# Dilated 7x7 window attention, then 5x5 neighbourhood attention, on image batches

A Trainium2 kernel in raw Bass, and a series of changes to it. Each change is traced through the code, then its result is given.

The first phase walks 64 units: ScalarE gathers tokens from `xs`, TensorE projects, scores and weighs them, VectorE subtracts the softmax's maxima and normalises the weighed values, ScalarE computes its exponentials, GpSimd adds the residual into `xs`, and SP stores each image pair to `x1_dram`. The second phase walks eight heads and a draining iteration: SP loads pixels with halo rows, ScalarE normalises them into `xh`, and VectorE and GpSimd write products of shifted tiles into small rings. TensorE sums those tiles in PSUM with identity matmuls, and ScalarE copies the score sums to `sc`. VectorE, GpSimd, TensorE and ScalarE follow step lists made by `plan` there, and all engines are ordered by counting semaphores. The phases share `arena`, so `raw` lies over the first pair of `xs`, and `sc[1]` holds early raw pixels.

## The inputs

The reference program's inputs, by name, type and shape:

~~~text
x: float32 [16, 64, 56, 56]
L0_conv_bn_gamma: float32 [64]
L0_conv_bn_beta: float32 [64]
L0_conv_bn_mean: float32 [64]
L0_conv_bn_var: float32 [64]
L0_conv_qk_w: float32 [128, 64]
L0_conv_v_w: float32 [64, 64]
L1_conv_w_out: float32 [64, 64]
L1_conv_b_out: float32 [64]
~~~

## The kernel

This version passes the check below. Parts that the changes do not touch are left out, as marked.

~~~python
from contextlib import ExitStack
import concourse.bass as bass
from concourse import mybir
F32 = mybir.dt.float32
ALU = mybir.AluOpType
ACT = mybir.ActivationFunctionType
AX_X = mybir.AxisListType.X
P = 128
B, C, H, W = 16, 64, 56, 56
HW = H * W
BP = B // 2
BANK = 512
WS = 7
NI = H // WS
S = WS * WS
SP = 64
ELT = 4 * S
UT = 2 * ELT
HEADS_R = 8
UNITS = BP * NI
VW = 48
ATT_SCALE = 16 ** -0.5
BN_EPS = 1e-6
GN_EPS = 1e-5
CHUNKS = 7
STATS_UNIT = 6
STATS_OF = [range(CHUNKS + (BP - 1) * CHUNKS * q // (4 * STATS_UNIT), CHUNKS + (BP - 1) * CHUNKS * (q + 1) // (4 * STATS_UNIT))
            for q in range(4 * STATS_UNIT)]
PEEL = STATS_UNIT + 1
PAIRS_OF_TURN = [slice(0, 1), slice(1, BP), slice(0, BP)]
KS = 5
R = 2
RG = 8
GR = H // RG
HR = GR + 2 * R
WP = W + 2 * R
HALO = HR * WP
RAW = HR * W
PIX = GR * W
LH = 8
HD = C // LH
NK = KS * KS
CH = HD // 2
TILE = CH * (GR + R) * (W + R)
HALF_PLANE = [(0, 0), (0, 1), (0, 2)] + [(dy, dx) for dy in (1, 2) for dx in range(-2, 3)]
ALL_SHIFTS = [(dy, dx) for dy in range(-2, 3) for dx in range(-2, 3)]
def slot_of(dy, dx):
    return (dy + R) * KS + dx + R
def region(dy, dx):
    rows = GR + dy
    c0 = min(R, R - dx)
    return R - dy, rows, c0, W + abs(dx)
def segments(rows, cols):
    if rows * cols <= BANK:
        return [(0, rows)]
    half = (rows + 1) // 2
    return [(0, half), (half, rows)]
SLOTS = {"dve": 2, "pool": 3}
S_TILES = len(HALF_PLANE)
MAX_PARTS, SUB_PARTS = 4, KS
SOFT_STEPS = 2 * MAX_PARTS + SUB_PARTS + 1
RATES = {"dve": (1.04, 130.0), "pool": (2.15, 150.0), "pe": (1.67, 0.0), "act": (0.85, 250.0)}
SOFT_SAME = 4
GROUP = 4
SOFT_RUN = 1
SCORES_TO = 130e3
LATE_PIXELS = 6e3
def tile_columns(task):
    if task[0] == "s":
        _, rows, _, cols = region(*HALF_PLANE[task[1]])
        return CH * rows * cols
    return CH * PIX
def span(eng, columns, instructions=1):
    return columns * RATES[eng][0] + instructions * RATES[eng][1]
def plan(scores, values, soft_first=SOFT_STEPS, soft_last=0, norm_first=False, group=GROUP, scores_to=SCORES_TO,
         soft_run=SOFT_RUN):
    s = [("s", t, a) for t0 in range(0, S_TILES, 2) for a in range(2)
         for t in range(t0, min(t0 + 2, S_TILES))] if scores else []
    v = [list(range(NK)), list(range(NK))] if values else [[], []]
    n_s = len(s)
    free = {"dve": 0.0, "pool": 0.0, "pe": 0.0, "act": 0.0}
    used_up = {"dve": [], "pool": []}
    flying = []
    unsummed = [NK, NK]
    unscored = [2] * S_TILES
    copied = {}
    steps = []
    norms = [(1e3, (2, 1))] if norm_first else []
    softs = [(0.0, (1, m)) for m in range(soft_first, SOFT_STEPS)]
    exps = {"todo": min(SUB_PARTS, max(0, MAX_PARTS + SUB_PARTS - soft_first)), "end": 0.0, "run": 0}
    def act(ready, length, step):
        start = max(free["act"], ready)
        free["act"] = start + length
        steps.append((start, len(steps), step))
        return free["act"]
    def sum_until(time):
        while flying and min(flying)[0] <= time:
            end, who, task, columns = min(flying)
            flying.remove(min(flying))
# ... lines 100 to 103 left out
            used_up[who].append(free["pe"])
            steps.append((end, len(steps), (who, task)))
            if task[0] == "s":
                unscored[task[1]] -= 1
            if task[0] == "s" and not unscored[task[1]]:
                copied[task[1]] = act(free["pe"], 2 * span("act", PIX), ("copy", task[1]))
                if task[1] == S_TILES - 1:
                    softs.extend((copied[task[1]], (0, m)) for m in range(soft_last))
            if task[0] == "v":
                unsummed[task[1]] -= len(task[2])
                if not unsummed[task[1]]:
                    if task[1] == 0 or not scores:
                        norms.append((free["pe"], (1, task[1])))
                    if scores:
                        act(end, CH * span("act", RAW) + span("act", CH * PIX), ("pixels", task[1]))
    def vector_step(time, wait):
        if norms and (norms[0][0] <= time + 300 or wait):
            ready, step = norms.pop(0)
            start = max(time, ready)
            steps.append((start, len(steps), ("norm", step)))
            free["dve"] = start + span("dve", CH * PIX)
            return True
        if not softs or (exps["run"] >= soft_run and not wait):
            return False
        ready, (offset, m) = softs[0]
        if m >= MAX_PARTS + SUB_PARTS:
            ready = max(ready, exps["end"])
        if ready > time + 300 and not wait:
            return False
        softs.pop(0)
        exps["run"] += 1
        start = max(time, ready)
        steps.append((start, len(steps), ("soft", (offset, m))))
        sub = MAX_PARTS <= m < MAX_PARTS + SUB_PARTS
        free["dve"] = start + span("dve", KS * PIX if sub else 6 * PIX if m == SOFT_STEPS - 1 else NK * PIX // MAX_PARTS)
        if sub:
            exps["end"] = act(free["dve"], span("act", KS * PIX), ("exp", (offset, m - MAX_PARTS)))
            exps["todo"] -= offset
        return True
    while s or v[0] or v[1]:
        start = {}
        for w in ("dve", "pool"):
            n = len(used_up[w]) + sum(f[1] == w for f in flying)
            start[w] = free[w] if n < SLOTS[w] else \
                max(free[w], used_up[w][n - SLOTS[w]] if n - SLOTS[w] < len(used_up[w]) else float("inf"))
        who = "dve" if start["dve"] <= start["pool"] else "pool"
        time = start[who]
        if flying and min(flying)[0] <= time:
            sum_until(min(flying)[0])
            continue
        if who == "dve" and vector_step(time, False):
            continue
        half = 0 if v[0] else 1
        can_v = v[half] and exps["todo"] <= 0 and not any(n == (2, 1) for _, n in norms) and \
            (half == 0 or not (unsummed[0] or norms))
        can_s = s and (s[0][2] == 0 or time >= LATE_PIXELS or not norm_first)
        due = (n_s - len(s)) * scores_to < n_s * time
        if can_s and (due or not can_v):
            task = s.pop(0) + (who == "dve",)
            columns = tile_columns(task)
            length = span(who, columns)
            if who == "dve":
                columns //= 2
                length += span(who, columns)
        elif can_v:
            n = group if who == "dve" else 1
            task = ("v", half, tuple(v[half][:n]))
            v[half] = v[half][n:]
            columns = CH * PIX
            length = (2 * len(task[2]) - 1) * span(who, columns)
        else:
            if who == "dve" and not flying and vector_step(time, True):
                continue
            free[who] = time + 200
            continue
        if who == "dve":
            exps["run"] = 0
        free[who] = time + length
        flying.append((time + length, who, task, columns))
    sum_until(float("inf"))
    while vector_step(free["dve"], True):
        pass
    return [step for _, _, step in sorted(steps)]
ONLY_S = plan(True, False, soft_last=SOFT_SAME)
SECOND = plan(True, True, soft_first=SOFT_SAME, soft_last=SOFT_SAME, soft_run=2)
FULL = plan(True, True, soft_first=SOFT_SAME, soft_last=SOFT_SAME, norm_first=True)
LAST = plan(True, True, soft_first=SOFT_SAME, soft_last=SOFT_STEPS, norm_first=True, scores_to=67.5e3, group=2)
ONLY_V = plan(False, True, norm_first=True, group=3)
PLANS = [ONLY_S, SECOND] + [FULL] * (LH - 3) + [LAST, ONLY_V]
# ... lines 193 to 205 left out
def tiles_before(j, who):
    return before(j, lambda steps: count(steps, who))
# ... lines 208 to 215 left out
def build(nc, x, bn_gamma, bn_beta, bn_mean, bn_var, qk_w, v_w, w_out, b_out, out):
    x1_flat = nc.dram_tensor("x1_dram", (1, 2 * C * BP * HW + 2 * R * W), F32).ap()
    x1_dram = x1_flat[0:1, R * W:R * W + 2 * C * BP * HW].rearrange("o (p bp n) -> p (o bp) n", p=2 * C, bp=BP)
    attn_dram = nc.dram_tensor("attn_dram", (2, C, BP, RG, PIX), F32).ap()
# ... lines 220 to 222 left out
    with ExitStack() as ctx:
        def sem(name):
            return ctx.enter_context(nc.semaphore(name))
        consts = ctx.enter_context(nc.sbuf_tensor("consts", [P, 2400], F32))
        arena = ctx.enter_context(nc.sbuf_tensor("arena", [P, 50400], F32))
        PS = ctx.enter_context(nc.psum_tensor("PS", [P, 8, BANK], F32))
# ... lines 229 to 233 left out
        def room(n):
            used[1] += n
            assert used[1] <= 50400, used[1]
            return arena[:, used[1] - n:used[1]]
# ... lines 238 to 245 left out
        bn_inv, bn_off = const(1), const(1)
        chunk_stats = const(UNITS * 6)
        mean_var = const(BP * 2).rearrange("p (b s) -> p b s", s=2)
        g_mean, g_dev, g_std = const(BP), const(BP), const(BP)
# ... lines 250 to 257 left out
        t_scale, t_bias, t_tmp = const(BP), const(BP), const(BP)
        xs = room(BP * HW).rearrange("p (b n) -> p b n", b=BP)
        tok = [room(UT) for _ in range(2)]
        qk_sb = [[room(UT + SP) for _ in range(2)] for _ in range(2)]
        v_ch = [room(2 * 4 * SP).rearrange("p (e r s) -> p e r s", e=2, r=4) for _ in range(2)]
        k_bd = [room(2 * HEADS_R * S).rearrange("p (r h s) -> p r h s", r=2, h=HEADS_R) for _ in range(4)]
        v_bd = [[room(16 * VW).rearrange("p (g n) -> p g n", n=VW) for _ in range(2)] for _ in range(2)]
        probs = [room(HEADS_R * SP).rearrange("p (h s) -> p h s", s=SP) for _ in range(4)]
        row_max = [room(HEADS_R) for _ in range(2)]
        probs_T = [room(4 * P).rearrange("p (j n) -> p j n", j=4) for _ in range(2)]
        rden = [room(HEADS_R) for _ in range(2)]
        o_tok = [room(2 * 2 * 2 * C).rearrange("p (e u b c) -> p e u b c", b=2, e=2, u=2) for _ in range(2)]
        res = [room(UT) for _ in range(2)]
        used[1] = 0
        raw = room(CH * RAW)
        smax, lsum = room(PIX), room(PIX)
        lden = [room(PIX)]
        xh, sc = [], []
        for _ in range(2):
            xh.append(room(HD * HALO).rearrange("p (c h w) -> p c h w", c=HD, h=HR))
            sc.append(room(NK * PIX).rearrange("p (k n) -> p k n", k=NK))
            if len(sc) == 1:
                room(-used[1] % HW % 128)
                early_pairs = used[1] // HW
        raw_first = [raw] + [sc[1].rearrange("p k n -> p (k n)")[:, n * CH * RAW:(n + 1) * CH * RAW] for n in range(3)]
        dve_ring = [room(TILE) for _ in range(SLOTS["dve"])]
        dve_extra = [room(CH * PIX) for _ in range(2)]
        pool_ring = [room(TILE) for _ in range(SLOTS["pool"])]
        lden.append(room(PIX))
        o_loc = room(CH * PIX).rearrange("p (c n) -> p c n", c=CH)
        used[1] = 0
        x1_in = [room(HW) for _ in range(BP)]
        at_in = [room(HW) for _ in range(BP)]
        x_loaded = [sem(f"x_loaded{i}") for i in range(BP)]
        par_loaded = sem("par_loaded")
# ... lines 293 to 318 left out
        ot_done = sem("ot_done")
        x1_stats = sem("x1_stats")
        res_ready = sem("res_ready")
        added = sem("added")
        pair_ready = sem("pair_ready")
        sel_done = sem("sel_done")
        row_par_ready = sem("row_par_ready")
        no_rows_ready = sem("no_rows_ready")
        edges_stored = sem("edges_stored")
        pads_zeroed = sem("pads_zeroed")
        x1_stored = sem("x1_stored")
        raw_first_loaded = [sem(f"raw_first_loaded{n}") for n in range(4)]
        raw_loaded = [sem("raw_loaded0"), sem("raw_loaded1")]
        scaled = sem("scaled")
        xh_ready = sem("xh_ready")
        dprod = sem("dprod")
        dprod_used = sem("dprod_used")
        pprod = sem("pprod")
        pprod_used = sem("pprod_used")
        dlink = sem("dlink")
        sc_copied = sem("sc_copied")
# ... lines 340 to 352 left out
        def unit_pixels(u):
            off = (u // NI) * HW + (u % NI) * W
            first = arena[:, off:off + 1] if isinstance(u, int) else arena[:, bass.ds(off, 1)]
            return bass.AP(first.tensor, first.offset, [list(first.ap[0]), [1, NI], [NI * W, WS], [NI, WS]])
        def of_pair(t, u):
            return t[:, u // NI:u // NI + 1] if isinstance(u, int) else t[:, bass.ds(u // NI, 1)]
        def residue(buf, e, r):
            return buf[:, e * ELT + r:e * ELT + r + 4 * (SP - 1) + 1:4]
        def units(eng, unit, peel=1):
            for u in range(peel):
                unit(u, u % 2, u == 0, False)
            with eng.Fori(0, (UNITS - 1 - peel) // 2) as i:
                unit(peel + 2 * i, peel % 2, False, False)
                unit(peel + 1 + 2 * i, 1 - peel % 2, False, False)
            for u in range(peel + (UNITS - 1 - peel) // 2 * 2, UNITS):
                unit(u, u % 2, False, u == UNITS - 1)
        def heads(eng, iteration, looped=LH - 4):
            iteration(0, 0, True, False, PLANS[0])
            iteration(1, 1, True, True, PLANS[1])
            with eng.Fori(0, looped // 2) as i:
                iteration(2 + 2 * i, 0, True, True, FULL)
                iteration(3 + 2 * i, 1, True, True, FULL)
            for j in range(2 + looped, LH):
                iteration(j, j % 2, True, True, PLANS[j])
            iteration(LH, 0, False, True, PLANS[LH])
        def multiply(eng, task, jp, buf):
            if task[0] == "s":
                _, t, a, _ = task
                dy, dx = HALF_PLANE[t]
                r0, rows, c0, cols = region(dy, dx)
                X = xh[jp][:, a * CH:(a + 1) * CH]
                tile = buf[:, 0:CH * rows * cols].rearrange("p (c h w) -> p c h w", c=CH, h=rows)
                return [(tile, X[:, :, r0:r0 + rows, c0:c0 + cols],
                         X[:, :, r0 + dy:r0 + dy + rows, c0 + dx:c0 + dx + cols])]
            _, half, ks = task
            X = xh[1 - jp][:, half * CH:(half + 1) * CH]
            ops = []
            for m, k in enumerate(ks):
                dst = dve_extra[m % 2] if m else buf[:, 0:CH * PIX]
                dy, dx = ALL_SHIFTS[k]
                weight = sc[1 - jp][:, k, :].rearrange("p (h w) -> p h w", w=W)
# ... lines 394 to 416 left out
        def _(sp):
# ... lines 418 to 422 left out
                sp.dma_start(w_nat[2][rows, rows], v_w).then_inc(par_loaded, 16)
                sp.dma_start(w_nat[3][rows, rows], w_out).then_inc(par_loaded, 16)
                for n, v in enumerate((bn_gamma, bn_beta, bn_mean, bn_var, b_out)):
                    sp.dma_start(par[rows, n:n + 1], v.rearrange("(c o) -> c o", o=1)).then_inc(par_loaded, 16)
            for bp in range(1, BP):
                sp.dma_start(xs[:, bp, :], x_rows[:, bp, :]).then_inc(x_loaded[bp], 16)
            sp.wait_ge(no_rows_ready, 1)
            sp.dma_start(x1_flat[0:1, 0:R * W], no_rows[0:1, :]).then_inc(edges_stored, 16)
            sp.dma_start(x1_flat[0:1, R * W + 2 * C * BP * HW:], no_rows[0:1, :]).then_inc(edges_stored, 16)
            for bp in range(BP):
                sp.wait_ge(added, NI * (bp + 1))
                sp.dma_start(x1_dram[:, bp, :], xs[:, bp, :]).then_inc(x1_stored, 16)
            sp.wait_ge(x1_stored, 16 * BP)
            sp.wait_ge(edges_stored, 32)
            def load_half(j, a):
                early = isinstance(j, int) and j < 2
                buf = (raw_first[2 * j + a] if early else raw).rearrange("p (c n) -> p c n", c=CH)
                loaded = raw_first_loaded[2 * j + a] if early else raw_loaded[a]
                for b2 in range(2):
                    off = b2 * C * BP * HW + (j * HD + a * CH) * BP * HW
                    at = x1_flat[0:1, off:off + 1] if isinstance(j, int) else x1_flat[0:1, bass.ds(off, 1)]
                    src = bass.AP(at.tensor, at.offset, [[PIX, C], [BP * HW, CH], [1, RAW]])
                    sp.dma_start(buf[b2 * C:(b2 + 1) * C], src).then_inc(loaded, 16)
            def store_half(j, a):
                for b2 in range(2):
                    c0 = j * HD + a * CH
                    dst = attn_dram[b2, c0:c0 + CH] if isinstance(j, int) else attn_dram[b2, bass.ds(c0, CH)]
                    sp.dma_start(dst.rearrange("c bp rg n -> (bp rg) c n"),
                                 o_loc[b2 * C:(b2 + 1) * C]).then_inc(o_stored, 16)
            for j in range(2):
                for a in range(2):
                    if (j, a) == (0, 1):
                        sp.wait_ge(x1_stats, UNITS)
                    load_half(j, a)
            def reload_x1(bp):
                sp.dma_start(x1_in[bp], x1_dram[:, bp, :]).then_inc(x1_reloaded[bp], 16)
            def iteration(j, jp, do_s, do_v, steps):
                if isinstance(j, int) and j == LH:
                    sp.wait_ge(dprod, tiles_before(LH, "dve"))
                    sp.wait_ge(pprod, tiles_before(LH, "pool"))
                    sp.wait_ge(out_norm, 2 * (LH - 1))
                    sp.wait_ge(lden_done, LH)
                    for bp in range(early_pairs):
                        reload_x1(bp)
                for a in range(2):
                    if do_s and do_v and not (isinstance(j, int) and j + 1 >= LH):
                        sp.wait_ge(xh_ready, 2 * (j + 1) + a)
                        load_half(j + 1, a)
                    if do_v:
                        sp.wait_ge(out_norm, 2 * (j - 1) + a + 1)
                        store_half(j - 1, a)
            heads(sp, iteration)
            sp.wait_ge(o_stored, 16 * 4 * LH)
            for bp in range(BP):
                if bp >= early_pairs:
# ... lines 478 to 484 left out
        def _(pool):
# ... lines 486 to 546 left out
            def unit(u, up, first, last):
                for k in range(4):
                    if k % 2 == 0:
                        pool.wait_ge(proj_copied, 3 * u + k // 2 + 1)
                    if not first:
                        pool.wait_ge(s_done, 4 * u + k - 3)
                    expand_keys(k, up)
                    if k == 1 and not (isinstance(u, int) and u < 2):
                        add_residual(u - 2, up)
            units(pool, unit, peel=2)
            add_residual(UNITS - 2, 0)
            add_residual(UNITS - 1, 1)
            pool.wait_ge(x1_stored, 16 * BP)
            pool.wait_ge(x1_stats, UNITS)
            for q in xh:
                nc.gpsimd.memset(q[:, :, :, 0:R], 0.0)
                i = nc.gpsimd.memset(q[:, :, :, R + W:WP], 0.0)
            i.then_inc(pads_zeroed, 1)
            pool.wait_ge(pads_zeroed, 1)
            def iteration(j, jp, do_s, do_v, steps):
                n = 0
                seen = set()
                for who, task in steps:
                    if who != "pool":
                        continue
                    await_operands(pool, j, task, seen)
                    if not (isinstance(j, int) and j == 0 and n < SLOTS["pool"]):
                        pool.wait_ge(pprod_used, slot_free(j, n, "pool"))
                    (o, a, b), = multiply(pool, task, jp, pool_ring[n % SLOTS["pool"]])
                    nc.gpsimd.tensor_tensor(o, a, b, ALU.mult).then_inc(pprod, 1)
                    n += 1
            heads(pool, iteration)
        @block.scalar
        def _(act):
# ... lines 581 to 590 left out
            def gather(u, up):
                nc.scalar.activation(tok[up].rearrange("p (i a c) -> p i a c", i=NI, a=WS), unit_pixels(u),
                                     ACT.Identity, bias=of_pair(t_bias, u), scale=of_pair(t_scale, u)
                                     ).then_inc(tok_ready, 1)
# ... lines 595 to 597 left out
            def copy_v(u, up):
                act.wait_ge(proj_done, 3 * u + 3)
                nc.scalar.activation(v_ch[up][:, :, :, 0:S], PS[:, 0, 0:UT].rearrange("p (e s r) -> p e r s", e=2, r=4),
                                     ACT.Relu).then_inc(proj_copied, 1)
            def place_values(u, up, e):
                act.wait_ge(vtr_done, u + 1)
                groups = PS[:, 1, e * 2 * P:(e + 1) * 2 * P].rearrange("p (g n) -> p g n", n=16)
                for h in range(2):
                    rows = slice(h * SP, h * SP + S)
                    i = nc.scalar.activation(v_bd[up][e][rows, :, h * 16:h * 16 + 16], groups[rows], ACT.Copy)
                i.then_inc(vbd_ready, 1)
            def exponentials(n, k):
                act.wait_ge(sub_done, n + 1)
                nc.scalar.activation(probs[k][:, :, 0:S], probs[k][:, :, 0:S], ACT.Exp,
                                     scale=ATT_SCALE).then_inc(exp_done, 1)
            def copy_transposed(n, k, ready=True):
                act.wait_ge(pt_done, n + 1)
                if not (isinstance(n, int) and n < 2):
                    act.wait_ge(pv_done, n - 1)
                nc.scalar.activation(probs_T[k % 2].rearrange("p j n -> p (j n)"), PS[:, 4 + k % 2, :],
                                     ACT.Copy).then_inc(pt_copied, 1)
            gather(0, 0)
            for b2 in range(2):
                copy_qk(0, 0, b2)
            copy_v(0, 0)
            def unit(u, up, first, last):
                for k in range(4):
                    n = 4 * u + k
                    if not (first and k == 0):
                        copy_transposed(n - 1, (k - 1) % 4)
                    exponentials(n, k)
                    if k < 2:
                        place_values(u, up, k)
                    if not last:
                        if k == 0:
                            gather(u + 1, 1 - up)
                        elif k < 3:
                            copy_qk(u + 1, 1 - up, k - 1)
                        else:
                            copy_v(u + 1, 1 - up)
                if isinstance(u, int) and u == STATS_UNIT:
                    group_roots(1)
                    nc.scalar.preload_act_table(ACT.Exp)
                    act.wait_ge(affine_ready, 2)
            units(act, unit, peel=PEEL)
            copy_transposed(4 * UNITS - 1, 3)
            group_roots(2)
            nc.scalar.preload_act_table(ACT.Exp)
            act.wait_ge(row_par_ready, 1)
            def param(n, c):
                return row_par[:, n * C + c:n * C + c + 1] if isinstance(c, int) else \
                    row_par[:, bass.ds(n * C + c, 1)]
            def normalise_half(j, jp, a):
                if isinstance(j, int) and j < 2:
                    act.wait_ge(raw_first_loaded[2 * j + a], 32)
                else:
                    act.wait_ge(raw_loaded[a], 32 * (j - 1))
                buf = (raw_first[2 * j + a] if isinstance(j, int) and j < 2 else raw).rearrange("p (c n) -> p c n", c=CH)
                for c in range(CH):
                    chan = j * HD + a * CH + c
                    i = nc.scalar.activation(xh[jp][:, a * CH + c, :, R:R + W],
                                             buf[:, c, :].rearrange("p (h w) -> p h w", w=W),
                                             ACT.Identity, bias=param(1, chan), scale=param(0, chan))
                i.then_inc(scaled, 1)
                act.wait_ge(scaled, 2 * j + a + 1)
                for n, h in enumerate((0, R + GR)):
                    rows = xh[jp][:, a * CH:(a + 1) * CH, h:h + R, R:R + W]
                    i = nc.scalar.activation(rows, rows, ACT.Copy, scale=edge[:, n:n + 1])
                i.then_inc(xh_ready, 1)
            def copy_scores(j, jp, t, steps):
                await_sums(act, j, steps, lambda task: task[:2] == ("s", t))
                dy, dx = HALF_PLANE[t]
                r0, rows, c0, cols = region(dy, dx)
                segs = segments(rows, cols)
                for sy, sx, py, px in {(dy, dx, 0, 0), (-dy, -dx, -dy, -dx)}:
                    top, left = R + py - r0, R + px - c0
                    dst = sc[jp][:, slot_of(sy, sx), :].rearrange("p (h w) -> p h w", w=W)
                    for s, (a, b) in enumerate(segs):
                        lo, hi = max(a, top), min(b, top + GR)
                        if lo >= hi:
                            continue
                        src = PS[:, 2 * (t % 2) + s, 0:(b - a) * cols].rearrange("p (h w) -> p h w", w=cols)
                        i = nc.scalar.activation(dst[:, lo - top:hi - top], src[:, lo - a:hi - a, left:left + W],
                                                 ACT.Copy)
                i.then_inc(sc_copied, 1)
            def iteration(j, jp, do_s, do_v, steps):
                if not do_s:
                    return
                if isinstance(j, int) and j == 0:
                    for head in range(2):
                        for a in range(2):
                            normalise_half(head, head, a)
                else:
                    act.wait_ge(dprod, tiles_before(j, "dve"))
                    act.wait_ge(pprod, tiles_before(j, "pool"))
                for kind, task in steps:
                    if kind == "copy":
                        copy_scores(j, jp, task, steps)
                    elif kind == "exp":
                        offset, m = task
                        act.wait_ge(lsub_done, SUB_PARTS * (j - offset) + m + 1)
                        v = sc[(jp + offset) % 2][:, m * KS:(m + 1) * KS, :].rearrange("p k n -> p (k n)")
                        nc.scalar.activation(v, v, ACT.Exp).then_inc(lexp_done, 1)
                    elif kind == "pixels" and not (isinstance(j, int) and j + 1 >= LH):
                        await_products(act, j, steps, task)
                        normalise_half(j + 1, 1 - jp, task)
            heads(act, iteration)
        @block.vector
        def _(dve):
# ... lines 707 to 789 left out
            def order_tokens(u, up):
# ... lines 791 to 793 left out
                for e in range(2):
                    src = PS[:, 7, e * 2 * P:(e + 1) * 2 * P].rearrange("p (h r s) -> p h r s", h=2, r=2)[:, :, :, 0:S]
                    dst = res[up][:, e * ELT:(e + 1) * ELT].rearrange("p (s r h) -> p h r s", r=2, h=2)
                    nc.vector.tensor_copy(dst, src).then_inc(res_ready, 1)
            def unit(u, up, first, last):
                for k in range(4):
                    n = 4 * u + k
                    subtract_max(n, k)
                    if not (first and k < 2):
                        normalise(n - 2, (k - 2) % 4, up if k >= 2 else 1 - up)
                    if k == 3 and not first:
                        order_tokens(u - 1, 1 - up)
                    if k == 3 and not (isinstance(u, int) and u < 3):
                        unit_stats(u - 3)
                    if isinstance(u, int) and u < STATS_UNIT:
                        step(stats(STATS_OF[n]))
                    if isinstance(u, int) and u == STATS_UNIT and k >= 1:
                        i = group_stats(k - 1, 1, CHUNKS)
                        if k == 3:
                            affine(group_stats(3, 1, CHUNKS), PAIRS_OF_TURN[1])
            def unit_stats(u):
                s = chunk_stats[:, 6 * u:6 * u + 6] if isinstance(u, int) else chunk_stats[:, bass.ds(6 * u, 6)]
                nc.vector.bn_stats(s, unit_pixels(u)).then_inc(x1_stats, 1)
            units(dve, unit, peel=PEEL)
            normalise(4 * UNITS - 2, 2, 1)
            normalise(4 * UNITS - 1, 3, 1)
            order_tokens(UNITS - 1, 1)
            for u in range(UNITS - 3, UNITS):
                dve.wait_ge(added, u + 1)
                unit_stats(u)
            dve.wait_ge(x1_stats, UNITS)
            for stage in range(4):
                i = group_stats(stage, 2, NI)
# ... lines 827 to 838 left out
            def softmax_step(j, jp, m):
# ... lines 840 to 864 left out
                nc.vector.reciprocal(lden[jp], lsum).then_inc(lden_done, 1)
            def iteration(j, jp, do_s, do_v, steps):
                n, done = 0, tiles_before(j, "dve")
                linked = before(j, links)
                seen = set()
                for who, task in steps:
                    if who == "norm":
                        offset, half = task
                        dve.wait_ge(lden_done, j - offset + 1)
                        if offset == 1:
                            await_sums(dve, j, steps, lambda t: t[:2] == ("v", half))
                        else:
                            dve.wait_ge(dprod_used, tiles_before(j, "dve"))
                            dve.wait_ge(pprod_used, tiles_before(j, "pool"))
                        norm_half(j - offset, (jp + offset) % 2, half)
                    if who == "soft":
                        offset, m = task
                        softmax_step(j - offset, (jp + offset) % 2, m)
                    if who != "dve":
                        continue
                    await_operands(dve, j, task, seen)
                    if not (isinstance(j, int) and j == 0 and n < SLOTS["dve"]):
                        dve.wait_ge(dprod_used, slot_free(j, n, "dve"))
                    buf = dve_ring[n % SLOTS["dve"]]
                    ops = multiply(dve, task, jp, buf)
                    if task[0] == "s":
                        _, rows, _, cols = region(*HALF_PLANE[task[1]])
                        w = CH // 2 * rows * cols
                        nc.vector.tensor_tensor(*ops[0], ALU.mult).then_inc(dlink, 1)
                        linked += 1
                        dve.wait_ge(dlink, linked)
                        nc.vector.tensor_tensor(buf[:, 0:w], buf[:, 0:w], buf[:, w:2 * w], ALU.add).then_inc(dprod, 1)
                    elif len(ops) == 1:
                        nc.vector.tensor_tensor(*ops[0], ALU.mult).then_inc(dprod, 1)
                    else:
                        total = buf[:, 0:CH * PIX]
                        nc.vector.tensor_tensor(*ops[0], ALU.mult).then_inc(dlink, 1)
                        dve.wait_ge(dprod, done + n)
                        nc.vector.tensor_tensor(*ops[1], ALU.mult).then_inc(dlink, 1)
                        linked += 2
                        summed = linked
                        for m in range(1, len(ops)):
                            if m + 1 < len(ops):
                                if m > 1:
                                    dve.wait_ge(dlink, summed)
                                nc.vector.tensor_tensor(*ops[m + 1], ALU.mult).then_inc(dlink, 1)
                                linked += 1
                            dve.wait_ge(dlink, summed)
                            i = nc.vector.tensor_tensor(total, total, dve_extra[m % 2], ALU.add)
                            if m + 1 < len(ops):
                                i.then_inc(dlink, 1)
                                linked += 1
                                summed = linked
                            else:
                                i.then_inc(dprod, 1)
                    n += 1
# ... lines 921 to 930 left out
        def _(pe):
# ... lines 932 to 936 left out
            def pair_means(turn, k):
                pe.wait_ge(gn_in, 2 * turn + k + 1)
                nc.tensor.matmul(PS[:, 1, 0:BP], pair_mean, t_tmp, start=True, stop=True).then_inc(gn_out, 1)
            pe.wait_ge(wT_ready, 2)
            for k in range(2):
                pair_means(0, k)
            def project_qk(u, up, b2):
                if b2 == 0:
                    pe.wait_ge(tok_ready, u + 1)
                if not (isinstance(u, int) and u == 0 and b2 == 0):
                    pe.wait_ge(proj_copied, 3 * u + b2)
                nc.tensor.matmul(PS[:, 0, 0:UT], wqk_T[b2], tok[up], start=True, stop=True).then_inc(proj_done, 1)
            def project_v(u, up):
                pe.wait_ge(proj_copied, 3 * u + 2)
                nc.tensor.matmul(PS[:, 0, 0:UT], wv_T, tok[up], start=True, stop=True).then_inc(proj_done, 1)
            def transpose_v(u, up):
                pe.wait_ge(proj_copied, 3 * u + 3)
                if not (isinstance(u, int) and u == 0):
                    pe.wait_ge(vbd_ready, 2 * u)
                for e in range(2):
                    for r in range(2):
                        i = nc.tensor.transpose(PS[:, 1, (2 * e + r) * P:(2 * e + r + 1) * P],
                                                v_ch[up][:, e, 2 * r:2 * r + 2, :].rearrange("p r s -> p (r s)"), ident)
                i.then_inc(vtr_done, 1)
            def scores(n, k, up):
                b2, e = k // 2, k % 2
                pe.wait_ge(kbd_ready, n + 1)
                if not (isinstance(n, int) and n < 2):
                    pe.wait_ge(sub_done, n - 1)
                for r in range(2):
                    dst = PS[r * SP:(r + 1) * SP, 2 + k % 2, :].rearrange("p (h s) -> p h s", s=SP)[:, :, 0:S]
                    i = nc.tensor.matmul(dst, residue(qk_sb[up][b2], e, r), k_bd[k][:, r], start=True, stop=True)
                i.then_inc(s_done, 1)
            def transpose_probs(n, k):
                pe.wait_ge(exp_done, n + 1)
                if not (isinstance(n, int) and n < 2):
                    pe.wait_ge(pt_copied, n - 1)
                for j in range(4):
                    i = nc.tensor.transpose(PS[:, 4 + k % 2, j * P:(j + 1) * P],
                                            probs[k][:, 2 * j:2 * j + 2, :].rearrange("p h s -> p (h s)"), ident)
                i.then_inc(pt_done, 1)
            def weigh_values(n, k, up, vbd):
# ... lines 979 to 983 left out
                for j in range(4):
                    g = b2 * 4 + j
                    i = nc.tensor.matmul(PS[:, 6, 2 * VW * j:2 * VW * (j + 1)], probs_T[k % 2][:, j, :],
                                         v_bd[up][e][:, g:g + 9:8, :], start=True, stop=True)
                i.then_inc(pv_done, 1)
            def transpose_output(u, up):
# ... lines 990 to 992 left out
                for e in range(2):
                    for h in range(2):
                        q = 2 * e + h
                        i = nc.tensor.transpose(PS[:, 7, q * P:(q + 1) * P], o_tok[up][:, e, h].rearrange("p b c -> p (b c)"), ident)
                i.then_inc(ot_done, 1)
            for b2 in range(2):
                project_qk(0, 0, b2)
            project_v(0, 0)
            def unit(u, up, first, last):
                for k in range(4):
                    n = 4 * u + k
                    scores(n, k, up)
                    if k == 0:
                        transpose_v(u, up)
                    if not (first and k == 0):
                        transpose_probs(n - 1, (k - 1) % 4)
                    if not (first and k < 2):
                        m = (k - 2) % 4
                        weigh_values(n - 2, m, up if k >= 2 else 1 - up,
                                     2 * u + m % 2 + 1 - (0 if k >= 2 else 2))
                    if not last:
                        if k in (1, 2):
# ... lines 1015 to 1024 left out
            units(pe, unit, peel=PEEL)
            transpose_probs(4 * UNITS - 1, 3)
            for k in (2, 3):
                weigh_values(4 * UNITS - 4 + k, k, 1, 2 * UNITS)
            transpose_output(UNITS - 1, 1)
            for k in range(2):
                pair_means(2, k)
            pe.wait_ge(pair_ready, 1)
            nc.tensor.transpose(PS[0:2 * BP, 1, 0:P], g_pair, ident).then_inc(sel_done, 1)
            pe.wait_ge(pair_ready, 2)
            for n in range(2):
                for b2 in range(2):
                    i = nc.tensor.matmul(PS[b2 * C:(b2 + 1) * C, 2, n * C:(n + 1) * C], row_sel[0:2 * BP, n * C:(n + 1) * C],
                                         pair_T[0:2 * BP, b2 * C:(b2 + 1) * C], start=True, stop=True)
            i.then_inc(sel_done, 1)
            def iteration(j, jp, do_s, do_v, steps):
                made = {"dve": tiles_before(j, "dve"), "pool": tiles_before(j, "pool")}
                n = {"dve": 0, "pool": 0}
                tiles = [step for step in steps if step[0] in ("dve", "pool")]
                sums = {}
                for _, task in tiles:
                    sums.setdefault(task[:2], []).append(task)
                for who, task in tiles:
                    first, last = task == sums[task[:2]][0], task == sums[task[:2]][-1]
                    ring, ready, used_up = (dve_ring, dprod, dprod_used) if who == "dve" else \
                        (pool_ring, pprod, pprod_used)
                    buf = ring[n[who] % SLOTS[who]]
                    n[who] += 1
                    pe.wait_ge(ready, made[who] + n[who])
                    if task[0] == "s":
                        _, t, a, folded = task
                        chans = CH // 2 if folded else CH
                        _, rows, _, cols = region(*HALF_PLANE[t])
                        if first and not (isinstance(j, int) and j == 0 and t < 2):
                            pe.wait_ge(sc_copied, S_TILES * j + copies_until(steps, t - 2))
                        for c in range(chans):
                            for s, (lo, hi) in enumerate(segments(rows, cols)):
                                i = nc.tensor.matmul(
                                    PS[:, 2 * (t % 2) + s, 0:(hi - lo) * cols], ident,
                                    buf[:, (c * rows + lo) * cols:(c * rows + hi) * cols],
                                    start=(first and c == 0), stop=(last and c == chans - 1))
                        i.then_inc(used_up, 1)
                    else:
                        _, half, ks = task
                        if first and not (isinstance(j, int) and j == 1 and half == 0):
                            pe.wait_ge(out_norm, 2 * (j - 1) + half)
                        for c in range(CH):
                            i = nc.tensor.matmul(PS[:, 4 + c, 0:PIX], ident, buf[:, c * PIX:(c + 1) * PIX],
                                                 start=first, stop=last)
                        i.then_inc(used_up, 1)
# ... lines 1075 to 1084 left out
_INS = ["x", "L0_conv_bn_gamma", "L0_conv_bn_beta", "L0_conv_bn_mean", "L0_conv_bn_var", "L0_conv_qk_w",
        "L0_conv_v_w", "L1_conv_w_out", "L1_conv_b_out"]
def kernel(**inputs):
# ... lines 1088 to 1093 left out
    for name in _INS:
        a = _np.ascontiguousarray(inputs[name])
        arrays[f"in_{name}_dram"] = a
        args.append(nc.dram_tensor(f"in_{name}_dram", a.shape, _mybir.dt.from_np(a.dtype), kind="ExternalInput").ap())
    args.append(nc.dram_tensor("out_dram", (B, C, H, W), _mybir.dt.float32, kind="ExternalOutput").ap())
# ... lines 1099 to 1102 left out
~~~

## The check

Each version is built for the chip and then run in the instruction-level simulator with its race detector on. The run must end, and the outputs must be finite and agree with the reference within bounds. A version can fail by a data race (a PSUM bank conflict among them), a semaphore race, a deadlock, NaN or inf, wrong values, a read of memory that it has not written, or a refusal by the build. The simulator fills memory that was never written with NaN and refuses most reads of bytes that still belong to an earlier tile.

## Change 1, to the kernel above

~~~diff
--- before.py
+++ after.py
@@ -26,6 +26,8 @@
 STATS_UNIT = 6
 STATS_OF = [range(CHUNKS + (BP - 1) * CHUNKS * q // (4 * STATS_UNIT), CHUNKS + (BP - 1) * CHUNKS * (q + 1) // (4 * STATS_UNIT))
             for q in range(4 * STATS_UNIT)]
+TV = 0
+PV = 0
 PEEL = STATS_UNIT + 1
 PAIRS_OF_TURN = [slice(0, 1), slice(1, BP), slice(0, BP)]
 KS = 5
@@ -60,11 +62,20 @@
 MAX_PARTS, SUB_PARTS = 4, KS
 SOFT_STEPS = 2 * MAX_PARTS + SUB_PARTS + 1
 RATES = {"dve": (1.04, 130.0), "pool": (2.15, 150.0), "pe": (1.67, 0.0), "act": (0.85, 250.0)}
+GROUP = 4
+GROUP_LAST = 3
+SCORES_FROM, SCORES_TO = 0.0, 130e3
+LATE_PIXELS = 6e3
+SECOND_TO = 130e3
+SECOND_RUN = 2
+SECOND_GROUP = 4
+LAST_GROUP = 2
+LAST_TO = 67.5e3
+LAST_RUN = 1
 SOFT_SAME = 4
-GROUP = 4
+SOFT_FROM = 0.0
+MARGIN = dict(dve=0.0, pool=0.0)
 SOFT_RUN = 1
-SCORES_TO = 130e3
-LATE_PIXELS = 6e3
 def tile_columns(task):
     if task[0] == "s":
         _, rows, _, cols = region(*HALF_PLANE[task[1]])
@@ -72,6 +83,7 @@
     return CH * PIX
 def span(eng, columns, instructions=1):
     return columns * RATES[eng][0] + instructions * RATES[eng][1]
+MODEL = []
 def plan(scores, values, soft_first=SOFT_STEPS, soft_last=0, norm_first=False, group=GROUP, scores_to=SCORES_TO,
          soft_run=SOFT_RUN):
     s = [("s", t, a) for t0 in range(0, S_TILES, 2) for a in range(2)
@@ -86,7 +98,7 @@
     copied = {}
     steps = []
     norms = [(1e3, (2, 1))] if norm_first else []
-    softs = [(0.0, (1, m)) for m in range(soft_first, SOFT_STEPS)]
+    softs = [(SOFT_FROM, (1, m)) for m in range(soft_first, SOFT_STEPS)]
     exps = {"todo": min(SUB_PARTS, max(0, MAX_PARTS + SUB_PARTS - soft_first)), "end": 0.0, "run": 0}
     def act(ready, length, step):
         start = max(free["act"], ready)
@@ -157,7 +169,7 @@
         can_v = v[half] and exps["todo"] <= 0 and not any(n == (2, 1) for _, n in norms) and \
             (half == 0 or not (unsummed[0] or norms))
         can_s = s and (s[0][2] == 0 or time >= LATE_PIXELS or not norm_first)
-        due = (n_s - len(s)) * scores_to < n_s * time
+        due = (n_s - len(s)) * (scores_to - SCORES_FROM) < n_s * (time - SCORES_FROM)
         if can_s and (due or not can_v):
             task = s.pop(0) + (who == "dve",)
             columns = tile_columns(task)
@@ -268,6 +280,8 @@
         rden = [room(HEADS_R) for _ in range(2)]
         o_tok = [room(2 * 2 * 2 * C).rearrange("p (e u b c) -> p e u b c", b=2, e=2, u=2) for _ in range(2)]
         res = [room(UT) for _ in range(2)]
+        window_end = used[1]
+        assert used[1] <= 50400
         used[1] = 0
         raw = room(CH * RAW)
         smax, lsum = room(PIX), room(PIX)
@@ -327,7 +341,6 @@
         edges_stored = sem("edges_stored")
         pads_zeroed = sem("pads_zeroed")
         x1_stored = sem("x1_stored")
-        raw_first_loaded = [sem(f"raw_first_loaded{n}") for n in range(4)]
         raw_loaded = [sem("raw_loaded0"), sem("raw_loaded1")]
         scaled = sem("scaled")
         xh_ready = sem("xh_ready")
@@ -367,14 +380,14 @@
             for u in range(peel + (UNITS - 1 - peel) // 2 * 2, UNITS):
                 unit(u, u % 2, False, u == UNITS - 1)
         def heads(eng, iteration, looped=LH - 4):
-            iteration(0, 0, True, False, PLANS[0])
-            iteration(1, 1, True, True, PLANS[1])
+            iteration(0, 0, True, False, ONLY_S)
+            iteration(1, 1, True, True, SECOND)
             with eng.Fori(0, looped // 2) as i:
                 iteration(2 + 2 * i, 0, True, True, FULL)
                 iteration(3 + 2 * i, 1, True, True, FULL)
             for j in range(2 + looped, LH):
-                iteration(j, j % 2, True, True, PLANS[j])
-            iteration(LH, 0, False, True, PLANS[LH])
+                iteration(j, j % 2, True, True, FULL if j + 1 < LH else LAST)
+            iteration(LH, 0, False, True, ONLY_V)
         def multiply(eng, task, jp, buf):
             if task[0] == "s":
                 _, t, a, _ = task
@@ -435,14 +448,12 @@
             sp.wait_ge(x1_stored, 16 * BP)
             sp.wait_ge(edges_stored, 32)
             def load_half(j, a):
-                early = isinstance(j, int) and j < 2
-                buf = (raw_first[2 * j + a] if early else raw).rearrange("p (c n) -> p c n", c=CH)
-                loaded = raw_first_loaded[2 * j + a] if early else raw_loaded[a]
+                buf = (raw_first[2 * j + a] if isinstance(j, int) and j < 2 else raw).rearrange("p (c n) -> p c n", c=CH)
                 for b2 in range(2):
                     off = b2 * C * BP * HW + (j * HD + a * CH) * BP * HW
                     at = x1_flat[0:1, off:off + 1] if isinstance(j, int) else x1_flat[0:1, bass.ds(off, 1)]
                     src = bass.AP(at.tensor, at.offset, [[PIX, C], [BP * HW, CH], [1, RAW]])
-                    sp.dma_start(buf[b2 * C:(b2 + 1) * C], src).then_inc(loaded, 16)
+                    sp.dma_start(buf[b2 * C:(b2 + 1) * C], src).then_inc(raw_loaded[a], 16)
             def store_half(j, a):
                 for b2 in range(2):
                     c0 = j * HD + a * CH
@@ -626,8 +637,8 @@
                     if not (first and k == 0):
                         copy_transposed(n - 1, (k - 1) % 4)
                     exponentials(n, k)
-                    if k < 2:
-                        place_values(u, up, k)
+                    if k - PV in (0, 1):
+                        place_values(u, up, k - PV)
                     if not last:
                         if k == 0:
                             gather(u + 1, 1 - up)
@@ -648,10 +659,7 @@
                 return row_par[:, n * C + c:n * C + c + 1] if isinstance(c, int) else \
                     row_par[:, bass.ds(n * C + c, 1)]
             def normalise_half(j, jp, a):
-                if isinstance(j, int) and j < 2:
-                    act.wait_ge(raw_first_loaded[2 * j + a], 32)
-                else:
-                    act.wait_ge(raw_loaded[a], 32 * (j - 1))
+                act.wait_ge(raw_loaded[a], 32 * (j + 1))
                 buf = (raw_first[2 * j + a] if isinstance(j, int) and j < 2 else raw).rearrange("p (c n) -> p c n", c=CH)
                 for c in range(CH):
                     chan = j * HD + a * CH + c
@@ -1002,7 +1010,7 @@
                 for k in range(4):
                     n = 4 * u + k
                     scores(n, k, up)
-                    if k == 0:
+                    if k == TV:
                         transpose_v(u, up)
                     if not (first and k == 0):
                         transpose_probs(n - 1, (k - 1) % 4)
~~~

The change adds named planning constants, lets `heads` name its plans directly, and counts the early loads of heads 0 and 1 on `raw_loaded[a]` in place of the four `raw_first_loaded` semaphores. Two things are to be checked: whether the plans that `heads` passes match those counted through `PLANS`, and whether `raw_loaded[a]` at `32 * (j + 1)` means that head `j`'s own two loads have landed.

`PLANS` holds `ONLY_S`, `SECOND`, five times `FULL`, `LAST` and `ONLY_V`, at indices 0 to 8. `heads` now passes `ONLY_S` and `SECOND` to iterations 0 and 1, `FULL` to 2 to 5 in the loop and to 6, `LAST` to 7 and `ONLY_V` to 8. The steps that run match those counted through `PLANS`.

`load_half(0, 0)` issues two loads that each add 16 to `raw_loaded[0]`, and `load_half(1, 0)` adds two more to the same semaphore. Between them SP waits only on `x1_stats`, which VectorE raises. No SP line before `load_half(1, 0)` waits for the first two loads, so four transfers can be in flight on one counter.

`normalise_half(0, 0, 0)` waits for 32. The Trainium skill, page "DMA: Bandwidth & Descriptors", states that a transfer's engines raise the semaphore separately, and that a later DMA's early completions can fill an earlier one's count. Head 1's increments can therefore complete the 32 while part of head 0's pixels is missing. `raw_loaded[1]` has the same fault, but ScalarE reaches it later.

Verdict: it fails with a semaphore race.

Result: the version failed with a semaphore race.

~~~text
SemaphoreRace: Activation (I-1684) waits for semaphore $146 raw_loaded0 >= 32, which can be met by SP (I-98) (incremented it to 16), SP (I-99) (incremented it to 32) and also by SP (I-103) (incremented it to 48), SP (I-104) (incremented it to 64): on hardware the wait may pass after either.
~~~

## Change 2, to the kernel above

~~~diff
--- before.py
+++ after.py
@@ -429,31 +429,38 @@
             sp.wait_ge(no_rows_ready, 1)
             sp.dma_start(x1_flat[0:1, 0:R * W], no_rows[0:1, :]).then_inc(edges_stored, 16)
             sp.dma_start(x1_flat[0:1, R * W + 2 * C * BP * HW:], no_rows[0:1, :]).then_inc(edges_stored, 16)
-            for bp in range(BP):
+            def store_x1(bp):
                 sp.wait_ge(added, NI * (bp + 1))
                 sp.dma_start(x1_dram[:, bp, :], xs[:, bp, :]).then_inc(x1_stored, 16)
-            sp.wait_ge(x1_stored, 16 * BP)
-            sp.wait_ge(edges_stored, 32)
-            def load_half(j, a):
+            def load_half(j, a, g0=0, g1=C):
                 early = isinstance(j, int) and j < 2
                 buf = (raw_first[2 * j + a] if early else raw).rearrange("p (c n) -> p c n", c=CH)
                 loaded = raw_first_loaded[2 * j + a] if early else raw_loaded[a]
                 for b2 in range(2):
-                    off = b2 * C * BP * HW + (j * HD + a * CH) * BP * HW
+                    off = (b2 * C + j * HD + a * CH) * BP * HW + g0 * PIX
                     at = x1_flat[0:1, off:off + 1] if isinstance(j, int) else x1_flat[0:1, bass.ds(off, 1)]
-                    src = bass.AP(at.tensor, at.offset, [[PIX, C], [BP * HW, CH], [1, RAW]])
-                    sp.dma_start(buf[b2 * C:(b2 + 1) * C], src).then_inc(loaded, 16)
+                    src = bass.AP(at.tensor, at.offset, [[PIX, g1 - g0], [BP * HW, CH], [1, RAW]])
+                    sp.dma_start(buf[b2 * C + g0:b2 * C + g1], src).then_inc(loaded, 16)
             def store_half(j, a):
                 for b2 in range(2):
                     c0 = j * HD + a * CH
                     dst = attn_dram[b2, c0:c0 + CH] if isinstance(j, int) else attn_dram[b2, bass.ds(c0, CH)]
                     sp.dma_start(dst.rearrange("c bp rg n -> (bp rg) c n"),
                                  o_loc[b2 * C:(b2 + 1) * C]).then_inc(o_stored, 16)
-            for j in range(2):
-                for a in range(2):
-                    if (j, a) == (0, 1):
-                        sp.wait_ge(x1_stats, UNITS)
-                    load_half(j, a)
+            for bp in range(BP - 1):
+                store_x1(bp)
+            sp.wait_ge(edges_stored, 32)
+            sp.wait_ge(x1_stored, 16 * (BP - 1))
+            sp.wait_ge(x1_stats, NI)
+            split = (BP - 1) * RG - 1
+            load_half(0, 0, 0, split)
+            store_x1(BP - 1)
+            sp.wait_ge(x1_stored, 16 * BP)
+            load_half(0, 0, split, C)
+            sp.wait_ge(x1_stats, UNITS)
+            load_half(0, 1)
+            for a in range(2):
+                load_half(1, a)
             def reload_x1(bp):
                 sp.dma_start(x1_in[bp], x1_dram[:, bp, :]).then_inc(x1_reloaded[bp], 16)
             def iteration(j, jp, do_s, do_v, steps):
@@ -649,7 +656,7 @@
                     row_par[:, bass.ds(n * C + c, 1)]
             def normalise_half(j, jp, a):
                 if isinstance(j, int) and j < 2:
-                    act.wait_ge(raw_first_loaded[2 * j + a], 32)
+                    act.wait_ge(raw_first_loaded[2 * j + a], 64 if (j, a) == (0, 0) else 32)
                 else:
                     act.wait_ge(raw_loaded[a], 32 * (j - 1))
                 buf = (raw_first[2 * j + a] if isinstance(j, int) and j < 2 else raw).rearrange("p (c n) -> p c n", c=CH)
@@ -684,15 +691,16 @@
                 if not do_s:
                     return
                 if isinstance(j, int) and j == 0:
-                    for head in range(2):
-                        for a in range(2):
-                            normalise_half(head, head, a)
+                    for a in range(2):
+                        normalise_half(0, 0, a)
                 else:
                     act.wait_ge(dprod, tiles_before(j, "dve"))
                     act.wait_ge(pprod, tiles_before(j, "pool"))
                 for kind, task in steps:
                     if kind == "copy":
                         copy_scores(j, jp, task, steps)
+                        if isinstance(j, int) and j == 0 and task in (4, 8):
+                            normalise_half(1, 1, task // 8)
                     elif kind == "exp":
                         offset, m = task
                         act.wait_ge(lsub_done, SUB_PARTS * (j - offset) + m + 1)
~~~

The change splits the first `load_half(0, 0)` into groups below and from `split`, issues the first part before the last pair's store, and moves head 1's normalisation between head 0's score copies. Two things are to be checked: whether all of `x1_flat` read by `load_half(0, 0, 0, split)` is already stored, and whether `sc[1]` keeps its raw pixels until `normalise_half(1, 1, a)` reads them.

`x1_dram` starts `R * W` = 112 elements into `x1_flat`, `PIX` is 392 and `RAW` is 616. Group `g` of a channel therefore reads from `g * 392 - 112` to `g * 392 + 504` of that channel's 25088 pixels. `split` is 55, so the highest group loaded early is 54. It ends at 21672, below 21952, where the last pair begins.

Group 0 starts 112 elements before its channel. For `b2` = 0 the half has channels 0 to 3. Channel 0 finds the stored edge rows there, but channels 1 to 3 find the last two rows of the last pair of channels 0 to 2. The wait `x1_stored` at `16 * (BP - 1)` covers the first seven pairs only, and `store_x1(BP - 1)` is issued after this load. Those rows of `x1_dram` have never been written when they are read.

The pixels in `sc[1]` are safe: `ONLY_S` has no value tasks, and head 0's copies and softmax steps touch `sc[0]`. The load of group 0 alone brings in unwritten memory.

Verdict: it produces NaN or inf.

Result: the version produced NaN or inf.

~~~text
NonfiniteError: x1_dram has 336 nan elements, 0.24793388429752067%
~~~

## Change 3, to the kernel above

~~~diff
--- before.py
+++ after.py
@@ -429,31 +429,39 @@
             sp.wait_ge(no_rows_ready, 1)
             sp.dma_start(x1_flat[0:1, 0:R * W], no_rows[0:1, :]).then_inc(edges_stored, 16)
             sp.dma_start(x1_flat[0:1, R * W + 2 * C * BP * HW:], no_rows[0:1, :]).then_inc(edges_stored, 16)
-            for bp in range(BP):
+            def store_x1(bp):
                 sp.wait_ge(added, NI * (bp + 1))
                 sp.dma_start(x1_dram[:, bp, :], xs[:, bp, :]).then_inc(x1_stored, 16)
-            sp.wait_ge(x1_stored, 16 * BP)
-            sp.wait_ge(edges_stored, 32)
-            def load_half(j, a):
+            def load_half(j, a, g0=0, g1=C):
                 early = isinstance(j, int) and j < 2
                 buf = (raw_first[2 * j + a] if early else raw).rearrange("p (c n) -> p c n", c=CH)
                 loaded = raw_first_loaded[2 * j + a] if early else raw_loaded[a]
                 for b2 in range(2):
-                    off = b2 * C * BP * HW + (j * HD + a * CH) * BP * HW
+                    off = (b2 * C + j * HD + a * CH) * BP * HW + g0 * PIX
                     at = x1_flat[0:1, off:off + 1] if isinstance(j, int) else x1_flat[0:1, bass.ds(off, 1)]
-                    src = bass.AP(at.tensor, at.offset, [[PIX, C], [BP * HW, CH], [1, RAW]])
-                    sp.dma_start(buf[b2 * C:(b2 + 1) * C], src).then_inc(loaded, 16)
+                    src = bass.AP(at.tensor, at.offset, [[PIX, g1 - g0], [BP * HW, CH], [1, RAW]])
+                    sp.dma_start(buf[b2 * C + g0:b2 * C + g1], src).then_inc(loaded, 16)
             def store_half(j, a):
                 for b2 in range(2):
                     c0 = j * HD + a * CH
                     dst = attn_dram[b2, c0:c0 + CH] if isinstance(j, int) else attn_dram[b2, bass.ds(c0, CH)]
                     sp.dma_start(dst.rearrange("c bp rg n -> (bp rg) c n"),
                                  o_loc[b2 * C:(b2 + 1) * C]).then_inc(o_stored, 16)
-            for j in range(2):
-                for a in range(2):
-                    if (j, a) == (0, 1):
-                        sp.wait_ge(x1_stats, UNITS)
-                    load_half(j, a)
+            for bp in range(BP - 1):
+                store_x1(bp)
+            sp.wait_ge(edges_stored, 32)
+            sp.wait_ge(x1_stored, 16 * (BP - 1))
+            sp.wait_ge(x1_stats, NI)
+            split = (BP - 1) * RG - 1
+            load_half(0, 0, 1, split)
+            store_x1(BP - 1)
+            sp.wait_ge(x1_stored, 16 * BP)
+            load_half(0, 0, 0, 1)
+            load_half(0, 0, split, C)
+            sp.wait_ge(x1_stats, UNITS)
+            load_half(0, 1)
+            for a in range(2):
+                load_half(1, a)
             def reload_x1(bp):
                 sp.dma_start(x1_in[bp], x1_dram[:, bp, :]).then_inc(x1_reloaded[bp], 16)
             def iteration(j, jp, do_s, do_v, steps):
@@ -649,7 +657,7 @@
                     row_par[:, bass.ds(n * C + c, 1)]
             def normalise_half(j, jp, a):
                 if isinstance(j, int) and j < 2:
-                    act.wait_ge(raw_first_loaded[2 * j + a], 32)
+                    act.wait_ge(raw_first_loaded[2 * j + a], 96 if (j, a) == (0, 0) else 32)
                 else:
                     act.wait_ge(raw_loaded[a], 32 * (j - 1))
                 buf = (raw_first[2 * j + a] if isinstance(j, int) and j < 2 else raw).rearrange("p (c n) -> p c n", c=CH)
@@ -684,15 +692,16 @@
                 if not do_s:
                     return
                 if isinstance(j, int) and j == 0:
-                    for head in range(2):
-                        for a in range(2):
-                            normalise_half(head, head, a)
+                    for a in range(2):
+                        normalise_half(0, 0, a)
                 else:
                     act.wait_ge(dprod, tiles_before(j, "dve"))
                     act.wait_ge(pprod, tiles_before(j, "pool"))
                 for kind, task in steps:
                     if kind == "copy":
                         copy_scores(j, jp, task, steps)
+                        if isinstance(j, int) and j == 0 and task in (4, 8):
+                            normalise_half(1, 1, task // 8)
                     elif kind == "exp":
                         offset, m = task
                         act.wait_ge(lsub_done, SUB_PARTS * (j - offset) + m + 1)
~~~

The change loads groups 1 to `split - 1` of head 0's first half before the last pair's store, loads the other groups after it, and moves head 1's normalisation between head 0's score copies. Two things are to be checked: whether the early load's windows in `x1_flat`, halo rows included, lie in stored pairs, and whether every access to the part of `xs` under `raw` has finished.

Group `g` reads from `g * 392 - 112` to `g * 392 + 504` of its channel, since `x1_dram` starts `R * W` = 112 into `x1_flat`. Group 1 starts at 280, inside pair 0, and group 54 ends at 21672, below 21952, where pair 7 begins. All early windows lie in pairs 0 to 6, which `x1_stored` at 112 covers, with just seven stores issued by then. Groups 0 and 55 to 63 are loaded after the wait for `16 * BP`.

`raw` covers 2464 columns, inside pair 0's 3136, which, of the 64 units, 0 to 7 alone touch. Pair 0's store followed `added` at 8 and has landed. The residuals added there derive from `gather`, whose `t_scale` and `t_bias` derive from the first statistics, so those reads came earlier. `x1_stats` at `NI` covers the eight `bn_stats` reads.

Three calls with two loads each give 96 on `raw_first_loaded[0]`, exactly the awaited count. Head 1's pixels in `sc[1]` survive, because `ONLY_S` writes scores to `sc[0]` and has no value tasks; `scaled` still counts 1 to 4 in order.

Verdict: it passes the check.

Result: the version passed the check.
